# A change to a kernel

A Trainium2 kernel in Tile for eight cores. Each change is traced through the code before it is run; then its result is given, and at the end why.

## The kernel

This version passes the check below.

~~~python
import concourse.bass as bass
import concourse.tile as tile
from concourse import mybir
F32 = mybir.dt.float32
BF = mybir.dt.bfloat16
F16 = mybir.dt.float16
U16 = mybir.dt.uint16
A = mybir.AluOpType
AF = mybir.ActivationFunctionType
AX = mybir.AxisListType
GROUPS = [list(range(8))]
RND = 1.5 * 2.0**32
QS = 2.0**14
def input_shard_spec():
    return {
        "x": ("core_a", ("core_b", "hbm"), None),
        "ctx_1024": ("core_a", None, None),
        "L0_ffn_w_gate": (("core_a", "core_b", "hbm"), None),
        "L0_ffn_w_up": (("core_a", "core_b", "hbm"), None),
        "L0_ffn_w_down": (("core_a", "core_b", "hbm"), None),
    }
def kernel(tc, ins, outs):
    nc = tc.nc
    v, s, g, t, sy = nc.vector, nc.scalar, nc.gpsimd, nc.tensor, nc.sync
    x = ins["x"][:, :, :].rearrange("o (t p) d -> p (o t) d", p=128)
    out = outs[0][:, :, :].flatten().rearrange("(r t p d) -> t p r d", t=2, p=128, d=256)
    lowp = nc.allow_low_precision(reason="bf16 quantization scales")
    GH = [list(range(0, 6)), list(range(6, 12)), list(range(12, 16))]
    GB = [0, 96, 160]
    with (
        tc.tile_pool(name="sb", bufs=1) as P,
        tc.tile_pool(name="w2", bufs=2) as P2,
        tc.tile_pool(name="ps", bufs=1, space=bass.MemoryType.PSUM) as PS,
        lowp,
    ):
        def mm(o, l, r, start=True, stop=True, **kw):
            t.matmul(o, lhsT=l, rhs=r, start=start, stop=stop, **kw)
        def mmx(o, l, r, start=False):
            mm(o, l, r, start=start, stop=True, skip_group_check=True)
        def T(shape, dt, name):
            return PS.tile(shape, dt, name=name, tag="T", bufs=3)
        def B(shape, dt, name):
            return PS.tile(shape, dt, name=name, tag="S", bufs=2)
        def wload(eng, nm):
            w = P.tile([128, 2, 256], BF, name=nm)
            eng.dma_start(w[:], ins["L0_xattn_" + nm][:, :].rearrange("(k p) d -> p k d", p=128))
            return w
        rows = P.tile([128, 4, 256], BF, name="rows")
        def bload(eng, i, nm):
            eng.dma_start(rows[:, i, :], ins["L0_xattn_" + nm][:].unsqueeze(0).broadcast_to([128, 256]))
        xs = P.tile([128, 2, 256], BF, name="xs")
        ctx = P.tile([128, 256], BF, name="ctx")
        wgu = P.tile([128, 2, 256], BF, name="wgu")
        wd = P.tile([128, 352], BF, name="wd")
        gl = P.tile([128, 2], BF, name="gl")
        sy.dma_start(xs[:], x)
        s.dma_start(ctx[:77, :], ins["ctx_1024"][:, :, :].rearrange("o p d -> p (o d)"))
        wk = wload(sy, "Wk")
        bload(g, 0, "bk")
        wq = wload(s, "Wq")
        bload(g, 1, "bq")
        sy.dma_start(wgu[:88, 0, :], ins["L0_ffn_w_gate"][:, :])
        sy.dma_start(wgu[:88, 1, :], ins["L0_ffn_w_up"][:, :])
        wv = wload(sy, "Wv")
        for h in range(2):
            sy.dma_start(wd[32 * h : 32 * h + 32, :], ins["L0_ffn_w_down"][:, 352 * h : 352 * h + 352])
        sy.dma_start(gl[:, 0:1], ins["g_xattn"][:].unsqueeze(0).broadcast_to([128, 1]))
        sy.dma_start(gl[:, 1:2], ins["g_ffn"][:].unsqueeze(0).broadcast_to([128, 1]))
        wo = wload(sy, "Wo")
        ident = P.tile([128, 128], BF, name="ident")
        g.memset(ident[:], 0.0)
        g.affine_select(out=ident[:], in_=ident[:], compare_op=A.not_equal, fill=1.0, base=0, pattern=[[-1, 128]], channel_multiplier=1)
        kT = P.tile([128, 3, 77], BF, name="kT")
        v.memset(kT[96:128], 1.0)
        c128 = P.tile([128, 128], BF, name="c128")
        v.memset(c128[:], 1.0 / 128)
        mxp = P.tile([128, 6, 128], BF, name="mxp")
        v.memset(mxp[:], 0.0)
        vaug = P.tile([128, 16, 17], BF, name="vaug")
        v.memset(vaug[:], 1.0)
        v.memset(wd[64:128, :], 0.0)
        pw = P.tile([128, 2], F32, name="pw")
        v.memset(pw[:, 0:1], -0.5)
        v.memset(pw[:, 1:2], 0.5)
        kk = P.tile([128, 2], F32, name="kk")
        v.memset(kk[:, 0:1], 1.0)
        v.memset(kk[:, 1:2], 1e-24 * QS * QS)
        mask = P.tile([128, 6, 77], BF, name="mask")
        g.memset(mask[:], 1.0)
        g.affine_select(out=mask[:96], in_=mask[:96], compare_op=A.is_ge, fill=0.0, base=0, pattern=[[-16, 6], [0, 77]], channel_multiplier=1)
        g.affine_select(out=mask[:96], in_=mask[:96], compare_op=A.is_ge, fill=0.0, base=15, pattern=[[16, 6], [0, 77]], channel_multiplier=-1)
        g.affine_select(out=mask[96:128], in_=mask[96:128], compare_op=A.is_equal, fill=0.0, base=0, pattern=[[-1, 6], [0, 77]], channel_multiplier=1)
        bload(g, 2, "bv")
        bload(g, 3, "bo")
        mv1 = P.tile([128, 2, 2], F32, name="mv1")
        r1 = P.tile([128, 2, 1], F32, name="r1")
        ve1 = P.tile([128, 2, 1], F32, name="ve1")
        xn = P.tile([128, 2, 256], BF, name="xn")
        for tt in range(2):
            st = P2.tile([128, 6], F32, name="st")
            v.bn_stats(st[:], xs[:, tt, :])
            v.bn_aggr(mv1[:, tt, :], st[:])
        v.tensor_scalar(ve1[:], mv1[:, :, 1:2], 1e-5, 1.0, A.add, A.mult)
        g.tensor_tensor(r1[:], ve1[:], pw[:, 0:1].unsqueeze(1).broadcast_to([128, 2, 1]), A.pow)
        for tt in range(2):
            v.tensor_scalar(xn[:, tt, :], xs[:, tt, :], mv1[:, tt, 0:1], r1[:, tt, :], A.subtract, A.mult)
        pt = T([128, 2, 128], BF, "pt")
        for k in range(2):
            t.transpose(pt[:, k, :77], ctx[:77, k * 128 : k * 128 + 128], ident[:77, :77])
        ctxT = P.tile([128, 2, 77], BF, name="ctxT")
        s.copy(ctxT[:], pt[:, :, :77])
        pk = T([128, 3, 77], F32, "pk")
        for gi in range(3):
            ms = slice(GB[gi], GB[gi] + 96)
            for k in range(2):
                mm(pk[:96, gi, :], wk[:, k, ms], ctxT[:, k, :], start=(k == 0), stop=False)
            mm(pk[:96, gi, :], rows[:, 0, ms], c128[:, :77], start=False)
        s.copy(kT[:96], pk[:96])
        kmask = P.tile([128, 16, 77], BF, name="kmask")
        for gi in range(3):
            n, h0 = len(GH[gi]), GH[gi][0]
            v.tensor_tensor(kmask[:, h0 : h0 + n], kT[:, gi, :].unsqueeze(1).broadcast_to([128, n, 77]), mask[:, 6 - n :], A.mult)
        pb = T([128, 3], F32, "pb")
        for gi in range(3):
            mm(pb[:96, gi : gi + 1], rows[:, 1, GB[gi] : GB[gi] + 96], c128[:, 0:1])
        bqc = P.tile([128, 3], F32, name="bqc")
        s.copy(bqc[:96], pb[:96])
        xnT = P.tile([128, 2, 256], BF, name="xnT")
        for tt in range(2):
            px = T([128, 2, 128], BF, "px")
            for k in range(2):
                t.transpose(px[:, k, :], xn[:, tt, k * 128 : k * 128 + 128], ident[:])
            (v.tensor_copy if tt else s.copy)(xnT[:, :, tt * 128 : tt * 128 + 128], px[:])
        qT = P.tile([128, 3, 256], BF, name="qT")
        for gi in range(3):
            pq = T([128, 256], F32, "pq")
            for k in range(2):
                mm(pq[:96], wq[:, k, GB[gi] : GB[gi] + 96], xnT[:, k, :], start=(k == 0), stop=(k == 1))
            if gi == 1:
                v.tensor_scalar(qT[:96, gi, :], pq[:96], bqc[:96, gi : gi + 1], None, A.add)
            else:
                s.activation(qT[:96, gi, :], pq[:96], AF.Identity, bias=bqc[:96, gi : gi + 1], scale=1.0)
        def quant(src_red, src_j, np_, n, nb, guard, tag):
            am = P2.tile([128, n, nb], F32, name="am_" + tag)
            v.tensor_reduce(am[:np_], src_red, axis=AX.X, op=A.max, apply_absolute_value=True)
            sc = P2.tile([128, n, nb], BF, name="sc_" + tag)
            v.tensor_scalar(sc[:np_], am[:np_], QS / 6.0, guard, A.mult, A.max)
            iv = P2.tile([128, n, nb], BF, name="iv_" + tag)
            v.reciprocal(iv[:np_], sc[:np_])
            q = P2.tile([128, n, 16, nb], F16, name="q_" + tag)
            v.tensor_tensor(q[:np_], src_j, iv[:np_].unsqueeze(2).broadcast_to([np_, n, 16, nb]), A.mult)
            qi = P2.tile([128, n, 16, nb], F16, name="qi_" + tag)
            v.tensor_scalar(qi[:np_].bitcast(U16), q[:np_].bitcast(U16), RND, -RND, A.add, A.add)
            o = P2.tile([128, n, 16, nb], BF, name="o_" + tag)
            v.tensor_tensor(o[:np_], qi[:np_], sc[:np_].unsqueeze(2).broadcast_to([np_, n, 16, nb]), A.mult)
            return o
        evg = P.tile([128, 8, 4, 88], BF, name="evg")
        evd = P.tile([128, 8, 4, 64], BF, name="evd")
        mg = P.tile([128, 4, 88], BF, name="mg")
        md = P.tile([128, 4, 64], BF, name="md")
        tg = P.tile([128, 2], F32, name="tg")
        def gu_quant():
            og = quant(wgu[:88].rearrange("p u (b j) -> p u b j", j=16), wgu[:88].rearrange("p u (b j) -> p u j b", j=16), 88, 2, 16, 1e-12 * QS, "g")
            pg = T([128, 4, 88], BF, "pg")
            ogf = og[:88].rearrange("p u j b -> p u (j b)")
            for u in range(2):
                for k in range(2):
                    t.transpose(pg[:, 2 * u + k, :], ogf[:, u, k * 128 : k * 128 + 128], ident[:88, :88])
            s.activation(mg[:], pg[:], AF.Copy, scale=-1.0)
        def d_quant():
            od = quant(
                wd[:].rearrange("p (o b j) -> p o b j", o=1, j=16),
                wd[:].rearrange("p (o b j) -> p o j b", o=1, j=16), 128, 1, 22, 1e-12 * QS, "d")
            pd = T([128, 4, 128], BF, "pd")
            odf = od[:].rearrange("p o j b -> p (o j b)")
            for k in range(4):
                t.transpose(pd[:88, k, :], odf[:, k * 88 : k * 88 + 88], ident[:])
            s.activation(md[:88], pd[:88, :, :64], AF.Copy, scale=tg[:88, 1:2])
        def gather():
            with tc.collective(replica_groups=GROUPS, shared_outs=[evg[:], evd[:88]], sems=2) as cc:
                i0 = cc.remote_dma_broadcast_einops(evg[:], mg[:], remote_sem=cc.sems[0], repeat="R p k f -> S p R k f")
                i1 = cc.remote_dma_broadcast_einops(evd[:88], md[:88], remote_sem=cc.sems[1], repeat="R p k f -> S p R k f")
                cc.wait_inc(cc.sems[0], i0, acquire=[evg[:]])
                cc.wait_inc(cc.sems[1], i1, acquire=[evd[:88]])
        c128g = P.tile([128, 128], BF, name="c128g")
        x1 = PS.tile([128, 2, 256], F32, name="x1", tag="X1", bufs=1)
        def v_proj():
            s.activation(tg[:], gl[:], AF.Tanh)
            pv = T([128, 256], F32, "pv")
            for k in range(2):
                mm(pv[:77, :], ctxT[:, k, :], wv[:, k, :], start=(k == 0), stop=False)
            mm(pv[:77, :], c128[:, :77], rows[:, 2, :], start=False)
            s.copy(vaug[:77, :, :16], pv[:77, :].rearrange("p (h d) -> p h d", h=16))
        def x1_base():
            s.activation(c128g[:], c128[:], AF.Copy, scale=tg[:, 0:1])
            mmx(x1[:], ident[:], xs[:], start=True)
            mmx(x1[:], c128g[:], rows[:, 3, :].unsqueeze(1).broadcast_to([128, 2, 256]))
        sms, exs, avs, obs = {}, {}, {}, {}
        units = [(tt, gi) for tt in range(2) for gi in range(3)]
        def att_a(u):
            tt, gi = units[u]
            ts_, n, h0 = slice(tt * 128, tt * 128 + 128), len(GH[gi]), GH[gi][0]
            sm = T([128, n, 77], F32, "sm")
            mm(sm[:], qT[:96, gi, ts_], kmask[:96, h0 : h0 + n, :])
            c = 96 + 6 - n
            v.tensor_reduce(mxp[:, u, c : c + n], sm[:], axis=AX.X, op=A.max, negate=True)
        def att_b(u):
            tt, gi = units[u]
            ts_, n, h0 = slice(tt * 128, tt * 128 + 128), len(GH[gi]), GH[gi][0]
            pm = T([128, 128], BF, "pm")
            t.transpose(pm[:], mxp[:, u, :], ident[:])
            v.tensor_copy(qT[96:128, gi, ts_], pm[96:128, :])
            ss = B([128, 8, 128], F32, "ss")
            for i in range(n):
                mm(ss[:77, i, :], kmask[:, h0 + i, :], qT[:, gi, ts_])
            ex = P2.tile([128, 6, 128], BF, name="ex")
            s.activation(ex[:77, :n], ss[:77, :n], AF.Exp, scale=0.25)
            exs[u] = ex
        def att_c(u):
            tt, gi = units[u]
            n, h0 = len(GH[gi]), GH[gi][0]
            if gi == 0:
                avs[tt] = T([128, 16, 17], F32, "av")
            for i in range(n):
                mm(avs[tt][:, h0 + i, :], exs[u][:77, i, :], vaug[:77, h0 + i, :])
        oT = P.tile([128, 2, 256], BF, name="oT")
        def att_d(tt):
            ts_ = slice(tt * 128, tt * 128 + 128)
            av = avs[tt]
            rs = P2.tile([128, 16, 1], F32, name="rs")
            v.reciprocal(rs[:], av[:, :, 16:17])
            ob = P2.tile([128, 16, 16], BF, name="ob")
            v.scalar_tensor_tensor(ob[:], av[:, :, :16], tg[:, 0:1], rs[:].broadcast_to([128, 16, 16]), A.mult, A.mult)
            po = T([128, 2, 128], BF, "po")
            obf = ob[:].rearrange("p h d -> p (h d)")
            for k in range(2):
                t.transpose(po[:, k, :], obf[:, k * 128 : k * 128 + 128], ident[:])
            s.copy(oT[:, :, ts_], po[:])
            for k in range(2):
                mmx(x1[:, tt, :], oT[:, k, ts_], wo[:, k, :])
        eout = P.tile([128, 2, 8, 256], BF, name="eout")
        rrs, xqTs, hbs, hTs = {}, {}, {}, {}
        def ffn_a(tt):
            st = P2.tile([128, 6], F32, name="st2")
            mv = P2.tile([128, 2], F32, name="mv2")
            v.bn_stats(st[:], x1[:, tt, :])
            v.bn_aggr(mv[:], st[:])
            ve = P2.tile([128, 2], F32, name="ve2")
            v.scalar_tensor_tensor(ve[:], mv[:, 1:2].broadcast_to([128, 2]), 1e-5, kk[:], A.add, A.mult)
            rr = P2.tile([128, 2], F32, name="rr")
            g.tensor_tensor(rr[:], ve[:], pw[:], A.pow)
            rrs[tt] = rr
            cb = P2.tile([128, 16, 16], BF, name="cb")
            s.activation(cb[:], x1[:, tt, :].rearrange("p (b j) -> p j b", j=16), AF.Identity, bias=mv[:, 0:1], scale=-1.0)
            xq = quant(cb[:].rearrange("p j (o b) -> p o b j", o=1), cb[:].unsqueeze(1), 128, 1, 16, rr[:, 1:2], "x")
            pxq = T([128, 2, 128], BF, "pxq")
            xqf = xq[:].rearrange("p o j b -> p (o j b)")
            for k in range(2):
                t.transpose(pxq[:, k, :], xqf[:, k * 128 : k * 128 + 128], ident[:])
            xqT = P2.tile([128, 2, 128], BF, name="xqT")
            s.copy(xqT[:], pxq[:])
            xqTs[tt] = xqT
        def ffn_b(tt, cp):
            gu = B([128, 2, 512], F32, "gu")
            for u in range(2):
                for k in range(2):
                    mm(gu[:, u, :352], xqTs[tt][:, k, :], evg[:, 4 * cp : 4 * cp + 4, 2 * u + k, :], start=(k == 0), stop=(k == 1))
            sg = P2.tile([128, 16, 22], BF, name="sg")
            s.activation(sg[:], gu[:, 0, :352].rearrange("p (b j) -> p j b", j=16), AF.Silu, scale=rrs[tt][:, 0:1])
            hb = P2.tile([128, 1, 16, 22], BF, name="hb")
            v.scalar_tensor_tensor(hb[:, 0], gu[:, 1, :352].rearrange("p (b j) -> p j b", j=16), rrs[tt][:, 0:1], sg[:], A.mult, A.mult)
            hbs[tt, cp] = hb
        def ffn_c(tt, cp):
            hb = hbs[tt, cp]
            hq = quant(hb[:].rearrange("p c j b -> p c b j"), hb[:], 128, 1, 22, 1e-12 * QS, "h")
            ph = T([128, 4, 128], BF, "ph")
            hqf = hq[:].rearrange("p c j b -> p (c j b)")
            for k in range(4):
                t.transpose(ph[:88, k, :], hqf[:, k * 88 : k * 88 + 88], ident[:])
            hT = P2.tile([128, 4, 128], BF, name="hT")
            s.copy(hT[:88], ph[:88])
            for jq in range(4):
                mmx(x1[:, tt, :], hT[:88, jq, :], evd[:88, :, jq, 32 * cp : 32 * cp + 32])
        def tail(tt):
            ot = P2.tile([128, 256], BF, name="ot")
            s.copy(ot[:], x1[:, tt, :])
            with tc.collective(replica_groups=GROUPS, shared_outs=[eout[:, tt]], sems=1) as cc:
                i0 = cc.remote_dma_broadcast_einops(eout[:, tt], ot[:], remote_sem=cc.sems[0], repeat="R p f -> S p R f")
                cc.wait_inc(cc.sems[0], i0, acquire=[eout[:, tt]])
            sy.dma_start(out[tt], eout[:, tt])
        gu_quant()
        att_a(0)
        att_a(1)
        v_proj()
        att_b(0)
        att_a(2)
        x1_base()
        att_b(1)
        att_a(3)
        att_c(0)
        d_quant()
        gather()
        att_b(2)
        att_a(4)
        att_c(1)
        att_b(3)
        att_a(5)
        att_c(2)
        att_d(0)
        att_b(4)
        att_c(3)
        att_b(5)
        ffn_a(0)
        att_c(4)
        att_c(5)
        att_d(1)
        ffn_b(0, 0)
        ffn_a(1)
        ffn_b(0, 1)
        ffn_c(0, 0)
        ffn_b(1, 0)
        ffn_c(0, 1)
        ffn_b(1, 1)
        tail(0)
        ffn_c(1, 0)
        ffn_c(1, 1)
        tail(1)
~~~

## The check

Each version is built for the chip and then run in the instruction-level simulator with its race detector on. The run must end, and the outputs must be finite and agree with the reference within bounds. A version can fail by a data race, a semaphore race, a deadlock, NaN or inf, wrong values, a read of memory that it has not written, or a refusal by the build. The simulator fills memory that was never written with NaN and refuses most reads of bytes that still belong to an earlier tile. Tile gives a tile its slot at its first write; tiles of one tag take their slots in the order in which the code first writes them, while other ready work may be reordered; a deadlock over slots is found when the kernel is built.

## Change 1, to the kernel above

~~~diff
--- before.py
+++ after.py
@@ -8,6 +8,7 @@
 A = mybir.AluOpType
 AF = mybir.ActivationFunctionType
 AX = mybir.AxisListType
+ET = mybir.EngineType
 GROUPS = [list(range(8))]
 RND = 1.5 * 2.0**32
 QS = 2.0**14
@@ -29,9 +30,10 @@
     GB = [0, 96, 160]
     with (
         tc.tile_pool(name="sb", bufs=1) as P,
-        tc.tile_pool(name="w2", bufs=2) as P2,
+        tc.tile_pool(name="w2", bufs=4) as P2,
         tc.tile_pool(name="ps", bufs=1, space=bass.MemoryType.PSUM) as PS,
         lowp,
+        tc.manual_schedule(engines={ET.DVE, ET.Activation, ET.PE, ET.SP}),
     ):
         def mm(o, l, r, start=True, stop=True, **kw):
             t.matmul(o, lhsT=l, rhs=r, start=start, stop=stop, **kw)
@@ -56,28 +58,25 @@
         sy.dma_start(xs[:], x)
         s.dma_start(ctx[:77, :], ins["ctx_1024"][:, :, :].rearrange("o p d -> p (o d)"))
         wk = wload(sy, "Wk")
-        bload(g, 0, "bk")
-        wq = wload(s, "Wq")
-        bload(g, 1, "bq")
+        wq = wload(sy, "Wq")
+        bload(sy, 0, "bk")
         sy.dma_start(wgu[:88, 0, :], ins["L0_ffn_w_gate"][:, :])
         sy.dma_start(wgu[:88, 1, :], ins["L0_ffn_w_up"][:, :])
+        bload(sy, 1, "bq")
         wv = wload(sy, "Wv")
         for h in range(2):
             sy.dma_start(wd[32 * h : 32 * h + 32, :], ins["L0_ffn_w_down"][:, 352 * h : 352 * h + 352])
+        bload(sy, 2, "bv")
         sy.dma_start(gl[:, 0:1], ins["g_xattn"][:].unsqueeze(0).broadcast_to([128, 1]))
         sy.dma_start(gl[:, 1:2], ins["g_ffn"][:].unsqueeze(0).broadcast_to([128, 1]))
         wo = wload(sy, "Wo")
-        ident = P.tile([128, 128], BF, name="ident")
-        g.memset(ident[:], 0.0)
-        g.affine_select(out=ident[:], in_=ident[:], compare_op=A.not_equal, fill=1.0, base=0, pattern=[[-1, 128]], channel_multiplier=1)
+        bload(sy, 3, "bo")
+        c128 = P.tile([128, 128], BF, name="c128")
+        v.memset(c128[:], 1.0 / 128)
         kT = P.tile([128, 3, 77], BF, name="kT")
         v.memset(kT[96:128], 1.0)
-        c128 = P.tile([128, 128], BF, name="c128")
-        v.memset(c128[:], 1.0 / 128)
-        mxp = P.tile([128, 6, 128], BF, name="mxp")
-        v.memset(mxp[:], 0.0)
         vaug = P.tile([128, 16, 17], BF, name="vaug")
-        v.memset(vaug[:], 1.0)
+        v.memset(vaug[:, :, 16:17], 1.0)
         v.memset(wd[64:128, :], 0.0)
         pw = P.tile([128, 2], F32, name="pw")
         v.memset(pw[:, 0:1], -0.5)
@@ -85,54 +84,64 @@
         kk = P.tile([128, 2], F32, name="kk")
         v.memset(kk[:, 0:1], 1.0)
         v.memset(kk[:, 1:2], 1e-24 * QS * QS)
+        eps = P.tile([128, 1], F32, name="eps")
+        v.memset(eps[:], 1e-5)
+        ident = P.tile([128, 128], BF, name="ident")
+        g.memset(ident[:], 0.0)
+        g.affine_select(out=ident[:], in_=ident[:], compare_op=A.not_equal, fill=1.0, base=0, pattern=[[-1, 128]], channel_multiplier=1)
+        m6 = P.tile([128, 6, 1], BF, name="m6")
+        g.memset(m6[:], 1.0)
+        g.affine_select(out=m6[:96], in_=m6[:96], compare_op=A.is_ge, fill=0.0, base=0, pattern=[[-16, 6], [0, 1]], channel_multiplier=1)
+        g.affine_select(out=m6[:96], in_=m6[:96], compare_op=A.is_ge, fill=0.0, base=15, pattern=[[16, 6], [0, 1]], channel_multiplier=-1)
+        g.affine_select(out=m6[96:128], in_=m6[96:128], compare_op=A.is_equal, fill=0.0, base=0, pattern=[[-1, 6], [0, 1]], channel_multiplier=1)
+        mxp = P.tile([128, 6, 128], BF, name="mxp")
+        g.memset(mxp[:], 0.0)
         mask = P.tile([128, 6, 77], BF, name="mask")
-        g.memset(mask[:], 1.0)
-        g.affine_select(out=mask[:96], in_=mask[:96], compare_op=A.is_ge, fill=0.0, base=0, pattern=[[-16, 6], [0, 77]], channel_multiplier=1)
-        g.affine_select(out=mask[:96], in_=mask[:96], compare_op=A.is_ge, fill=0.0, base=15, pattern=[[16, 6], [0, 77]], channel_multiplier=-1)
-        g.affine_select(out=mask[96:128], in_=mask[96:128], compare_op=A.is_equal, fill=0.0, base=0, pattern=[[-1, 6], [0, 77]], channel_multiplier=1)
-        bload(g, 2, "bv")
-        bload(g, 3, "bo")
+        s.copy(mask[:], m6[:].broadcast_to([128, 6, 77]))
         mv1 = P.tile([128, 2, 2], F32, name="mv1")
         r1 = P.tile([128, 2, 1], F32, name="r1")
-        ve1 = P.tile([128, 2, 1], F32, name="ve1")
+        ln1 = P.tile([128, 2, 1], F32, name="ln1")
         xn = P.tile([128, 2, 256], BF, name="xn")
         for tt in range(2):
             st = P2.tile([128, 6], F32, name="st")
             v.bn_stats(st[:], xs[:, tt, :])
             v.bn_aggr(mv1[:, tt, :], st[:])
-        v.tensor_scalar(ve1[:], mv1[:, :, 1:2], 1e-5, 1.0, A.add, A.mult)
-        g.tensor_tensor(r1[:], ve1[:], pw[:, 0:1].unsqueeze(1).broadcast_to([128, 2, 1]), A.pow)
-        for tt in range(2):
-            v.tensor_scalar(xn[:, tt, :], xs[:, tt, :], mv1[:, tt, 0:1], r1[:, tt, :], A.subtract, A.mult)
         pt = T([128, 2, 128], BF, "pt")
         for k in range(2):
             t.transpose(pt[:, k, :77], ctx[:77, k * 128 : k * 128 + 128], ident[:77, :77])
         ctxT = P.tile([128, 2, 77], BF, name="ctxT")
         s.copy(ctxT[:], pt[:, :, :77])
-        pk = T([128, 3, 77], F32, "pk")
+        s.activation(ln1[:], mv1[:, :, 1:2], AF.Ln, bias=eps[:], scale=1.0)
+        s.activation(r1[:], ln1[:], AF.Exp, scale=-0.5)
+        for tt in range(2):
+            v.tensor_scalar(xn[:, tt, :], xs[:, tt, :], mv1[:, tt, 0:1], r1[:, tt, :], A.subtract, A.mult)
+        pk = T([128, 3, 78], F32, "pk")
         for gi in range(3):
             ms = slice(GB[gi], GB[gi] + 96)
             for k in range(2):
-                mm(pk[:96, gi, :], wk[:, k, ms], ctxT[:, k, :], start=(k == 0), stop=False)
-            mm(pk[:96, gi, :], rows[:, 0, ms], c128[:, :77], start=False)
-        s.copy(kT[:96], pk[:96])
+                mm(pk[:96, gi, :77], wk[:, k, ms], ctxT[:, k, :], start=(k == 0), stop=False)
+            mm(pk[:96, gi, :77], rows[:, 0, ms], c128[:, :77], start=False)
+        s.copy(kT[:96], pk[:96, :, :77])
         kmask = P.tile([128, 16, 77], BF, name="kmask")
-        for gi in range(3):
+        def make_kmask(gi):
             n, h0 = len(GH[gi]), GH[gi][0]
             v.tensor_tensor(kmask[:, h0 : h0 + n], kT[:, gi, :].unsqueeze(1).broadcast_to([128, n, 77]), mask[:, 6 - n :], A.mult)
+        make_kmask(0)
+        xnT = P.tile([128, 2, 256], BF, name="xnT")
+        for tt in range(2):
+            px = T([128, 2, 128], BF, "px")
+            for k in range(2):
+                t.transpose(px[:, k, :], xn[:, tt, k * 128 : k * 128 + 128], ident[:])
+            (v.tensor_copy if tt else s.copy)(xnT[:, :, tt * 128 : tt * 128 + 128], px[:])
         pb = T([128, 3], F32, "pb")
         for gi in range(3):
             mm(pb[:96, gi : gi + 1], rows[:, 1, GB[gi] : GB[gi] + 96], c128[:, 0:1])
         bqc = P.tile([128, 3], F32, name="bqc")
         s.copy(bqc[:96], pb[:96])
-        xnT = P.tile([128, 2, 256], BF, name="xnT")
-        for tt in range(2):
-            px = T([128, 2, 128], BF, "px")
-            for k in range(2):
-                t.transpose(px[:, k, :], xn[:, tt, k * 128 : k * 128 + 128], ident[:])
-            (v.tensor_copy if tt else s.copy)(xnT[:, :, tt * 128 : tt * 128 + 128], px[:])
+        make_kmask(1)
+        make_kmask(2)
         qT = P.tile([128, 3, 256], BF, name="qT")
-        for gi in range(3):
+        def q_proj(gi):
             pq = T([128, 256], F32, "pq")
             for k in range(2):
                 mm(pq[:96], wq[:, k, GB[gi] : GB[gi] + 96], xnT[:, k, :], start=(k == 0), stop=(k == 1))
@@ -140,27 +149,34 @@
                 v.tensor_scalar(qT[:96, gi, :], pq[:96], bqc[:96, gi : gi + 1], None, A.add)
             else:
                 s.activation(qT[:96, gi, :], pq[:96], AF.Identity, bias=bqc[:96, gi : gi + 1], scale=1.0)
-        def quant(src_red, src_j, np_, n, nb, guard, tag):
+        def quant(src_red, src_j, np_, n, nb, guard, tag, eng=v):
             am = P2.tile([128, n, nb], F32, name="am_" + tag)
             v.tensor_reduce(am[:np_], src_red, axis=AX.X, op=A.max, apply_absolute_value=True)
+            yield
             sc = P2.tile([128, n, nb], BF, name="sc_" + tag)
             v.tensor_scalar(sc[:np_], am[:np_], QS / 6.0, guard, A.mult, A.max)
+            yield
             iv = P2.tile([128, n, nb], BF, name="iv_" + tag)
             v.reciprocal(iv[:np_], sc[:np_])
+            yield
             q = P2.tile([128, n, 16, nb], F16, name="q_" + tag)
-            v.tensor_tensor(q[:np_], src_j, iv[:np_].unsqueeze(2).broadcast_to([np_, n, 16, nb]), A.mult)
+            eng.tensor_tensor(q[:np_], src_j, iv[:np_].unsqueeze(2).broadcast_to([np_, n, 16, nb]), A.mult)
+            yield
             qi = P2.tile([128, n, 16, nb], F16, name="qi_" + tag)
-            v.tensor_scalar(qi[:np_].bitcast(U16), q[:np_].bitcast(U16), RND, -RND, A.add, A.add)
+            eng.tensor_scalar(qi[:np_].bitcast(U16), q[:np_].bitcast(U16), RND, -RND, A.add, A.add)
+            yield
             o = P2.tile([128, n, 16, nb], BF, name="o_" + tag)
-            v.tensor_tensor(o[:np_], qi[:np_], sc[:np_].unsqueeze(2).broadcast_to([np_, n, 16, nb]), A.mult)
+            eng.tensor_tensor(o[:np_], qi[:np_], sc[:np_].unsqueeze(2).broadcast_to([np_, n, 16, nb]), A.mult)
+            yield
             return o
         evg = P.tile([128, 8, 4, 88], BF, name="evg")
         evd = P.tile([128, 8, 4, 64], BF, name="evd")
         mg = P.tile([128, 4, 88], BF, name="mg")
         md = P.tile([128, 4, 64], BF, name="md")
         tg = P.tile([128, 2], F32, name="tg")
+        DQ = v
         def gu_quant():
-            og = quant(wgu[:88].rearrange("p u (b j) -> p u b j", j=16), wgu[:88].rearrange("p u (b j) -> p u j b", j=16), 88, 2, 16, 1e-12 * QS, "g")
+            og = yield from quant(wgu[:88].rearrange("p u (b j) -> p u b j", j=16), wgu[:88].rearrange("p u (b j) -> p u j b", j=16), 88, 2, 16, 1e-12 * QS, "g")
             pg = T([128, 4, 88], BF, "pg")
             ogf = og[:88].rearrange("p u j b -> p u (j b)")
             for u in range(2):
@@ -168,9 +184,9 @@
                     t.transpose(pg[:, 2 * u + k, :], ogf[:, u, k * 128 : k * 128 + 128], ident[:88, :88])
             s.activation(mg[:], pg[:], AF.Copy, scale=-1.0)
         def d_quant():
-            od = quant(
+            od = yield from quant(
                 wd[:].rearrange("p (o b j) -> p o b j", o=1, j=16),
-                wd[:].rearrange("p (o b j) -> p o j b", o=1, j=16), 128, 1, 22, 1e-12 * QS, "d")
+                wd[:].rearrange("p (o b j) -> p o j b", o=1, j=16), 128, 1, 22, 1e-12 * QS, "d", DQ)
             pd = T([128, 4, 128], BF, "pd")
             odf = od[:].rearrange("p o j b -> p (o j b)")
             for k in range(4):
@@ -184,8 +200,14 @@
                 cc.wait_inc(cc.sems[1], i1, acquire=[evd[:88]])
         c128g = P.tile([128, 128], BF, name="c128g")
         x1 = PS.tile([128, 2, 256], F32, name="x1", tag="X1", bufs=1)
+        def tanh_g():
+            eg = P.tile([128, 2], F32, name="eg")
+            s.activation(eg[:], gl[:], AF.Exp, scale=2.0)
+            ei = P.tile([128, 2], F32, name="ei")
+            v.tensor_scalar(eg[:], eg[:], 1.0, None, A.add)
+            v.reciprocal(ei[:], eg[:])
+            v.tensor_scalar(tg[:], ei[:], -2.0, 1.0, A.mult, A.add)
         def v_proj():
-            s.activation(tg[:], gl[:], AF.Tanh)
             pv = T([128, 256], F32, "pv")
             for k in range(2):
                 mm(pv[:77, :], ctxT[:, k, :], wv[:, k, :], start=(k == 0), stop=False)
@@ -240,11 +262,13 @@
                 mmx(x1[:, tt, :], oT[:, k, ts_], wo[:, k, :])
         eout = P.tile([128, 2, 8, 256], BF, name="eout")
         rrs, xqTs, hbs, hTs = {}, {}, {}, {}
-        def ffn_a(tt):
+        def ln2(tt):
             st = P2.tile([128, 6], F32, name="st2")
             mv = P2.tile([128, 2], F32, name="mv2")
             v.bn_stats(st[:], x1[:, tt, :])
+            yield
             v.bn_aggr(mv[:], st[:])
+            yield
             ve = P2.tile([128, 2], F32, name="ve2")
             v.scalar_tensor_tensor(ve[:], mv[:, 1:2].broadcast_to([128, 2]), 1e-5, kk[:], A.add, A.mult)
             rr = P2.tile([128, 2], F32, name="rr")
@@ -252,7 +276,8 @@
             rrs[tt] = rr
             cb = P2.tile([128, 16, 16], BF, name="cb")
             s.activation(cb[:], x1[:, tt, :].rearrange("p (b j) -> p j b", j=16), AF.Identity, bias=mv[:, 0:1], scale=-1.0)
-            xq = quant(cb[:].rearrange("p j (o b) -> p o b j", o=1), cb[:].unsqueeze(1), 128, 1, 16, rr[:, 1:2], "x")
+            yield
+            xq = yield from quant(cb[:].rearrange("p j (o b) -> p o b j", o=1), cb[:].unsqueeze(1), 128, 1, 16, rr[:, 1:2], "x")
             pxq = T([128, 2, 128], BF, "pxq")
             xqf = xq[:].rearrange("p o j b -> p (o j b)")
             for k in range(2):
@@ -260,7 +285,7 @@
             xqT = P2.tile([128, 2, 128], BF, name="xqT")
             s.copy(xqT[:], pxq[:])
             xqTs[tt] = xqT
-        def ffn_b(tt, cp):
+        def gate_up(tt, cp):
             gu = B([128, 2, 512], F32, "gu")
             for u in range(2):
                 for k in range(2):
@@ -270,17 +295,30 @@
             hb = P2.tile([128, 1, 16, 22], BF, name="hb")
             v.scalar_tensor_tensor(hb[:, 0], gu[:, 1, :352].rearrange("p (b j) -> p j b", j=16), rrs[tt][:, 0:1], sg[:], A.mult, A.mult)
             hbs[tt, cp] = hb
-        def ffn_c(tt, cp):
+        def h_quant(tt, cp):
             hb = hbs[tt, cp]
-            hq = quant(hb[:].rearrange("p c j b -> p c b j"), hb[:], 128, 1, 22, 1e-12 * QS, "h")
+            hq = yield from quant(hb[:].rearrange("p c j b -> p c b j"), hb[:], 128, 1, 22, 1e-12 * QS, "h")
+            hTs[tt, cp] = hq
+        def h_tr(tt, cp):
             ph = T([128, 4, 128], BF, "ph")
-            hqf = hq[:].rearrange("p c j b -> p (c j b)")
+            hqf = hTs[tt, cp][:].rearrange("p c j b -> p (c j b)")
             for k in range(4):
                 t.transpose(ph[:88, k, :], hqf[:, k * 88 : k * 88 + 88], ident[:])
             hT = P2.tile([128, 4, 128], BF, name="hT")
             s.copy(hT[:88], ph[:88])
+            hTs[tt, cp] = hT
+        def down(tt, cp):
             for jq in range(4):
-                mmx(x1[:, tt, :], hT[:88, jq, :], evd[:88, :, jq, 32 * cp : 32 * cp + 32])
+                mmx(x1[:, tt, :], hTs[tt, cp][:88, jq, :], evd[:88, :, jq, 32 * cp : 32 * cp + 32])
+        def run(gen, n=99):
+            for _ in range(n):
+                if next(gen, 0) == 0:
+                    return
+        def both(a, b):
+            la = lb = 1
+            while la or lb:
+                la = la and next(a, 0) != 0
+                lb = lb and next(b, 0) != 0
         def tail(tt):
             ot = P2.tile([128, 256], BF, name="ot")
             s.copy(ot[:], x1[:, tt, :])
@@ -288,40 +326,62 @@
                 i0 = cc.remote_dma_broadcast_einops(eout[:, tt], ot[:], remote_sem=cc.sems[0], repeat="R p f -> S p R f")
                 cc.wait_inc(cc.sems[0], i0, acquire=[eout[:, tt]])
             sy.dma_start(out[tt], eout[:, tt])
-        gu_quant()
+        gq, dq = gu_quant(), d_quant()
+        q_proj(0)
+        run(gq, 3)
+        q_proj(1)
         att_a(0)
+        q_proj(2)
         att_a(1)
+        run(gq, 1)
         v_proj()
         att_b(0)
+        run(gq, 1)
         att_a(2)
+        att_b(1)
+        run(gq)
+        att_c(0)
+        att_a(3)
+        tanh_g()
+        att_b(2)
         x1_base()
-        att_b(1)
-        att_a(3)
-        att_c(0)
-        d_quant()
-        gather()
-        att_b(2)
+        att_c(1)
         att_a(4)
-        att_c(1)
+        run(dq, 3)
         att_b(3)
-        att_a(5)
         att_c(2)
         att_d(0)
+        att_a(5)
+        run(dq)
+        gather()
+        l0 = ln2(0)
+        run(l0, 1)
         att_b(4)
+        run(l0, 2)
         att_c(3)
         att_b(5)
-        ffn_a(0)
+        run(l0)
         att_c(4)
         att_c(5)
         att_d(1)
-        ffn_b(0, 0)
-        ffn_a(1)
-        ffn_b(0, 1)
-        ffn_c(0, 0)
-        ffn_b(1, 0)
-        ffn_c(0, 1)
-        ffn_b(1, 1)
+        gate_up(0, 0)
+        l1 = ln2(1)
+        run(l1, 3)
+        gate_up(0, 1)
+        both(l1, h_quant(0, 0))
+        gate_up(1, 0)
+        h_tr(0, 0)
+        down(0, 0)
+        h01 = h_quant(0, 1)
+        run(h01, 2)
+        gate_up(1, 1)
+        both(h01, h_quant(1, 0))
+        h_tr(0, 1)
+        down(0, 1)
+        h_tr(1, 0)
+        run(h_quant(1, 1))
         tail(0)
-        ffn_c(1, 0)
-        ffn_c(1, 1)
+        down(1, 0)
+        h_tr(1, 1)
+        down(1, 1)
         tail(1)
~~~

### Trace

1. The hunks in order.
   - `ET` is defined. P2 goes from `bufs=2` to `bufs=4`, and `manual_schedule` covers DVE, Activation, PE and SP. Pool is left out.
   - The `Wq` load moves from `s` to `sy`. The four `rows` loads move from `g` to `sy`.
   - Constants are reordered. `vaug` gets its ones only in column 16, `eps` and `m6` are new, the `mxp` memset moves to Pool, and `mask` becomes an ACT copy of `m6`.
   - `r1` comes from Ln then Exp. `pk` grows to 78 columns, `kmask` becomes `make_kmask`, and `pb` moves after `px`.
   - `q_proj` becomes a function, and `quant` and its callers become generators.
   - `tanh_g` replaces the Tanh activation.
   - `ffn_a/b/c` become `ln2`, `gate_up`, `h_quant`, `h_tr` and `down`. `run` and `both` drive the generators, and the call order is rewritten.

2. SP loads. Do the moved loads have a destination overlap or a cast? The `rows[:, i, :]` slices 0 to 3 are disjoint, and `wq` has its own tile. The Trainium skill says a DMA that casts must come from GpSimd, so a float32 bias would be refused on `sy`. The bias dtype is not printed. `wk`, `xs` and `gl` are BF tiles loaded on `sy` in the code above, which shows those inputs are bf16 but proves nothing for the biases. This remains a small open risk.

3. `vaug`. Only `vaug[:, :, 16:17]` is preset, so is any element read unwritten? `v_proj` writes `vaug[:77, :, :16]`. `att_c` reads `vaug[:77, h0 + i, :]`, which is columns 0..16 of partitions 0..76. `v_proj()` precedes `att_c(0)`. Columns 0..15 of partitions 77..127 stay unwritten and no line reads them.

4. `m6` and `mask`. `m6` is [128,6,1], with Pool writing all partitions through the memset. For p<96 the selects keep 0 <= p-16i <= 15; for 96+r they keep r == i. These are the old conditions without the 77 dimension. The copy broadcasts the size-1 dimension to 77, so the `mask` values are the same. Source and destination are SBUF, which is legal for ACT.

5. `mxp`. Pool clears it whole. `att_a` overwrites columns c..c+n-1, with c=96 for n=6 and c=98 for n=4. The memset comes first in the code and the tile dependency orders it. GpSimd touches SBUF only.

6. LayerNorm. `ln1` = Ln(var+1e-5), `r1` = Exp(-0.5·ln1), which equals (var+1e-5)^-0.5. `eps` is [128,1], written by `v.memset` earlier. `mv1` is filled for both tt before the Ln. On ACT the order is mask copy, `ctxT` copy, Ln, Exp. On DVE the `xn` operations follow and wait on Exp, which itself needs only earlier DVE work. There is no cycle. The table error for exp stated by the skill is some hundreds of ULP, well below bf16 rounding of `xn`.

7. `pk`. 3·78·4 = 936 bytes, one bank. Matmuls write `:77` and the copy reads `:77`, so the padding is never read. `start=(k == 0)` for gi=1 clears the bank's bits, but by then group gi=0 has had its third matmul, so no open sum is lost.

8. Generators. A bare `yield` gives None, `None == 0` is false, and an exhausted generator gives 0. `run(gq, 3)` issues am, sc, iv; the next two calls issue q and qi; the final `run(gq)` issues o, the four transposes and the `mg` copy. `run(dq, 3)` is the same, and `run(dq)` finishes `md`. For `l0`, `run(l0, 1)` does bn_stats, `run(l0, 2)` does bn_aggr and then ve/rr/cb, and `run(l0)` runs the rest. In `both`, `la and next(a, 0) != 0` stays True on None, becomes False at the end, and the other generator carries on. Every generator runs out.

9. Names before use. `q_proj(0)` and `q_proj(1)` precede `att_a(0)`, and `q_proj(2)` precedes `att_a(1)` and `att_a(2)`. `tanh_g()` precedes `x1_base()`, `att_d(0)` and the `md` scale. Its arithmetic is 1-2/(e^{2g}+1) = tanh g. `gather()` comes after `mg` and `md` are written. `gate_up(0, 0)` needs `xqTs[0]`, set by `run(l0)`. `gate_up(1, 0)` needs `xqTs[1]`, set when `both(l1, ...)` ends.

10. `hTs` holds first hq, then hT. (0,0) is quantized in the first `both`, then `h_tr(0, 0)`, then `down(0, 0)`. (0,1) and (1,0) both end in the second `both` before their `h_tr`. (1,1) runs through `run(h_quant(1, 1))`, `h_tr(1, 1)`, `down(1, 1)`. `down` always sees the transposed tile.

11. T slots, with PE in written order. The writes run pt, pk, px, px, pb, pq0, pq1, sm0, pq2, sm1, pv, pm0, sm2, pm1, pg, av0, sm3, pm2, sm4, pm3, po, sm5, pd. Each tile but av is read out inside its own function. Could av0 block the ring? av0 lives to `att_d(0)` across sm3, pm2, sm4 and pm3. Slots come from a free pool, so two slots serve those one at a time. In `att_d`, av0 and po make two live. av1 starts at `att_c(3)`, after `att_d(0)`, and overlaps only pm5 and pxq, then po. The peak is two of three.

12. S slots and banks. `ss` and `gu` are 4096 bytes, two banks each, so 2·2 + 3 + 1 = 8 banks, unchanged. Each is read in the function that writes it.

13. P2 slots. `ex` has at most two or three live of four. At `att_b(3)` the live ones are units 2 and 3, and at `att_b(5)` units 4 and 5. hb, hT and the "h" quant tags have exactly four tiles each over the kernel. The "x" tags and st2, mv2, rr have two. No allocation waits on a later reader.

14. P2 space. The large tags are three 1024-byte g tiles, three 704-byte d tiles, three 512-byte x tiles, three 704-byte h tiles, ex 1536, hT 1024 and some 512 to 704 byte ones. The sum is roughly 15.5 KiB, about 62 KiB at four slots. P holds around 40 KiB. This is far below about 208 KiB.

15. `x1`. `x1_base` with `start=True` precedes `att_d(0)`. `tail(0)` follows `down(0, 1)`, and `tail(1)` follows `down(1, 1)`. The cb copy for tt=1 comes before any `down(1, ...)`. Tile serializes different engines on the one bank, and each such edge points backward in the code.

16. Cross-core order. Does a fixed order stall a send behind a peer? `gather` sends `mg` and `md`, built from local data. `tail(0)` sends `ot`, which needs only the earlier gather. The SP store of `out[0]` waits on the peers' `tail(0)`, none of which needs this core's `tail(1)`. Which engines carry the waits is not printed, but all cores run one order and no cycle shows.

17. Weighing. The interleaving is the main danger. The riskiest new access is the `hTs` and generator handoff, closed by `both(h01, h_quant(1, 0))` running both to their ends before `h_tr`. The narrowed `vaug` memset is closed by the `:77` bounds of its reader. What remains open is the bias dtype on `sy` and the collectives under manual order. The forecast is a pass.

Verdict before the run: it passes the check (chance of passing: 84 in 100).

### Result

The version passed the check.

## Why change 1 passed

A near version deadlocked:

~~~text
concourse.bass_interp.DeadlockException: Deadlock detected!
Tile hb_543 (needed by I-544, InstTensorScalarPtr from kernel.py::296) is waiting for a slot of tag 'hb' (without tag= or offset=, a tile's tag is its name) of pool 'w2' (bufs=2); all of that tag's slots are held by hb_481, hb_519.
If the tiles on a line above must be live at the same time, raise bufs= for their tag or give some of them another tag.
Core 0, ins I-546, InstReciprocal from kernel.py::160 deadlocked waiting for instruction I-544, InstTensorScalarPtr from kernel.py::296 to start in instruction I-546
[cut]
~~~

From that version to this one:

~~~diff
--- before.py
+++ after.py
@@ -31,5 +31,5 @@
     with (
         tc.tile_pool(name="sb", bufs=1) as P,
-        tc.tile_pool(name="w2", bufs=2) as P2,
+        tc.tile_pool(name="w2", bufs=4) as P2,
         tc.tile_pool(name="ps", bufs=1, space=bass.MemoryType.PSUM) as PS,
         lowp,
~~~

The tightest place is `gate_up(1, 1)`, called after `run(h01, 2)` and before `both(h01, h_quant(1, 0))`. At that point `h_quant(0, 1)` has issued only its reduce and scale. Its last read of `hb`, the multiply that writes `q`, comes later on DVE. The `hb` of (1, 0) has not been read at all. So two `hb` tiles are live when `gate_up(1, 1)` writes the next one.

With `bufs=2` that write needs a slot that only a later DVE instruction can free, and DVE is named in `tc.manual_schedule`. The message shows two edges of this cycle, and the code of `quant` gives the third. `hb_543` (I-544, a scalar-pointer instruction) waits because `hb_481` and `hb_519` hold the slots; by the order of the code these are the tiles of (0, 1) and (1, 0), since that of (0, 0) had its last read in the first `both`. I-546, the reciprocal of `quant`, waits for I-544 to start, and the multiply that would free the slot needs that reciprocal.

`tc.tile_pool(name="w2", bufs=4)` prevents it: the kernel makes only four `hb` tiles, so none waits for a release. The earlier kernel kept `bufs=2` safely: it had no `tc.manual_schedule`, and its code also wrote `ffn_c(0, 1)` whole before `ffn_b(1, 1)`.

The deciding rule, that a tag's tiles share its slots while DVE keeps code order, comes from the code and the message. A cycle found at build time gives no program for a chip.

The trace in hindsight. Step 13 decided it: "hb, hT and the "h" quant tags have exactly four tiles each", recounted as (0,0), (0,1), (1,0), (1,1), against four slots. It did not say that two slots would close a cycle in the fixed DVE order, and step 17 named the `hTs` handoff as riskiest, while the near run broke at the `hb` slot.

Step 2 rested on an unprinted bias dtype and step 16 on unprinted collective internals. The run settles both for the checker: the `sy` loads were accepted and the collectives ended.

To carry over. When an engine's order becomes manual and a consumer is split by yields, count the tiles of each tag still awaiting a later read on that engine at every new write, and compare the count with `bufs`.
